# A change to a kernel

A Trainium2 kernel in raw Bass. Each change is traced through the code before it is run; then its result is given, and at the end why.

## The inputs

From the reference program:

~~~python
kernel_name = 'mk_vit_tower_d1_tok_img1024_r4_e381e9'
~~~

The reference program's inputs, by name, type and shape:

~~~text
x: float32 [64, 3, 96, 96]
L0_tok_W: float32 [256, 768]
L0_tok_b: float32 [256]
L0_tok_cls_token: float32 [1, 1, 256]
L0_tok_pos_embedding: float32 [1, 37, 256]
L0_attn_Wq: float32 [256, 1024]
L0_attn_bq: float32 [1024]
L0_attn_Wk: float32 [256, 1024]
L0_attn_bk: float32 [1024]
L0_attn_Wv: float32 [256, 1024]
L0_attn_bv: float32 [1024]
L0_attn_Wo: float32 [1024, 256]
L0_attn_bo: float32 [256]
L0_ffn_q_node_w: float32 [15, 256]
L0_ffn_q_node_b: float32 [15]
L0_ffn_q_w1: float32 [16, 256, 64]
L0_ffn_q_b1: float32 [16, 64]
L0_ffn_q_w2: float32 [16, 64, 256]
L0_ffn_q_b2: float32 [16, 256]
L0_ffn_k_node_w: float32 [15, 256]
L0_ffn_k_node_b: float32 [15]
L0_ffn_k_w1: float32 [16, 256, 64]
L0_ffn_k_b1: float32 [16, 64]
L0_ffn_k_w2: float32 [16, 64, 256]
L0_ffn_k_b2: float32 [16, 256]
L0_ffn_v_node_w: float32 [15, 256]
L0_ffn_v_node_b: float32 [15]
L0_ffn_v_w1: float32 [16, 256, 64]
L0_ffn_v_b1: float32 [16, 64]
L0_ffn_v_w2: float32 [16, 64, 256]
L0_ffn_v_b2: float32 [16, 256]
~~~

## The kernel

This version passes the check below. Parts that the changes do not touch are left out, as marked.

~~~python
import concourse.bass as bass
from concourse import mybir
from contextlib import ExitStack
import numpy as np
IMAGES, CHANNELS, SIDE, PATCH, D = 64, 3, 96, 16, 256
PATCHES = (SIDE // PATCH) ** 2
PER_TILE = 3
ROWS = PER_TILE * (PATCHES + 1) + 1
TILES = -(-IMAGES // PER_TILE)
GT = 4
GROUPS = -(-TILES // GT)
TAIL = TILES - GT * (GROUPS - 1)
W = GT * ROWS
KX = CHANNELS * PATCH * PATCH // 128
KD = D // 128
HEADS, HD = 16, 64
PAIRS = HEADS // 2
INNER = HEADS * HD
TREES, LEAVES, NODES, LEAF_W = 3, 16, 15, 64
LEAF_ROWS = TREES * LEAVES
EPS = 1e-5
B, PAIR = 64, 2
TOKENS = TILES * ROWS
BLOCKS = TOKENS // B + LEAVES
STEPS, STEP = BLOCKS // PAIR, PAIR * B
CHUNK = 3
CHUNKS = STEPS // CHUNK
NBLOCKS, NSTEPS, NCHUNKS = TREES * BLOCKS, TREES * STEPS, TREES * CHUNKS
SLOTS_PER_TREE = BLOCKS * B
UP_COLS = LEAF_W + 1
UP_PACK = KD * LEAF_W + 2
W1_TREE, W2_TREE = LEAVES * UP_PACK, LEAVES * D
ROUND = 1.5 * 2.0 ** 23
DIGIT, DIGITS = LEAVES.bit_length() - 1, CHUNK * PAIR
assert LEAVES == 1 << DIGIT and LEAVES ** DIGITS <= 2 ** 24
XHI, XLO = 0, GT * KX * ROWS
WT = 2 * GT * KX * ROWS
WQ = WT + 2 * KX * D
WSIZE = 2 * KD * INNER
WK, WV, WO = WQ + WSIZE, WQ + 2 * WSIZE, WQ + 3 * WSIZE
ARENA = WO + WSIZE
STAGE = 1024
PIECES, _at = [], 0
_HALVES = [(w, WSIZE // 2, half * STAGE, STAGE) for half in range(2) for w in (WV, WQ, WK, WO)]
for _dst, _size, _off, _n in [(WT, KX * D, 0, STAGE), (WT, KX * D, STAGE, KX * D - STAGE), *_HALVES]:
    PIECES.append((_at, _n, _dst, _size, _off))
    _at += _n
WT_PIECES = 2
HALF_PIECES = 4
SLOTS = 4
CONSTS = 4
CONSTS2 = 9
XS_BUFS, W_BUFS, XT_BUFS, H_BUFS, Y_BUFS = 10, 3, 3, 3, 3
PLACE = W1_TREE + W2_TREE
AT_XN = 0
AT_Q = AT_XN + PLACE
AT_K = AT_Q + PLACE
AT_XS = AT_K + PLACE
AT_W = AT_XS + XS_BUFS * D
AT_W2B = AT_W + -(-W_BUFS * PAIR * UP_PACK // 8) * 8
AT_XT = AT_W2B + W_BUFS * D
AT_H = AT_XT + XT_BUFS * KD * STEP
AT_Y = AT_H + H_BUFS * STEP
AT_SOFT = AT_Y + Y_BUFS * CHUNK * D
AT_PROBS = AT_SOFT + W
AT_PROBST = AT_PROBS + W
AT_W2 = AT_PROBST + TILES * ROWS
BEHIND = 2 * 2 * W + 2 * GT * D + 2 * GT * 2 * ROWS + 2 * 2 * W + 2 * KD * W
assert AT_W2 + W2_TREE <= ARENA + BEHIND and W1_TREE <= AT_W2 - AT_SOFT
assert PLACE >= TILES * D and AT_Q >= WT and AT_K <= WK and AT_XS <= WO
def build_program(nc, x, weights, pos, tok, ident, cols, bo, bv, mask, mask_bias, steer, prefix, node_w, thr, iota, w1, w2, out):
    f32, f32r, bf16, i32 = mybir.dt.float32, mybir.dt.float32r, mybir.dt.bfloat16, mybir.dt.int32
    ALU, ACT, AX = mybir.AluOpType, mybir.ActivationFunctionType, mybir.AxisListType
    R = ROWS
    TL, LR = TREES * TILES, LEAF_ROWS
    xs = [nc.dram_tensor(f"xs{t}", (SLOTS_PER_TREE, D), f32) for t in range(TREES)]
    ys = [nc.dram_tensor(f"ys{t}", (SLOTS_PER_TREE, D), f32) for t in range(TREES)]
    with ExitStack() as ctx:
        def sb(name, shape, dt=f32):
            return ctx.enter_context(nc.sbuf_tensor("sb_" + name, shape, dt))
        def sem(name):
            return ctx.enter_context(nc.semaphore(name))
        base = -(-nc.sbuf_base // 32) * 32
        arena = sb("arena", [128, ARENA], f32r)
        q_sb = sb("q_sb", [128, 2, W])
        k_sb = sb("k_sb", [128, 2, W])
# ... lines 87 to 89 left out
        xT = sb("xT", [128, 2, KD, W], f32r)
        def over(name, at, shape):
            return nc.alloc_sbuf_tensor_at("over_" + name, shape, f32, offset=base + 4 * at)
        xn_all = over("xn_all", AT_XN, [128, TILES, D])
        v_got = over("v_got", AT_XN, [128, TILES, D])
        q_got = over("q_got", AT_Q, [128, TILES, D])
        out_sb = over("out", AT_Q, [128, TILES, D])
        k_got = over("k_got", AT_K, [128, TILES, D])
        xs_sb = over("xs", AT_XS, [128, XS_BUFS, D])
        w1_sb = [over(f"w1_{t}", at, [128, W1_TREE]) for t, at in enumerate((AT_Q, AT_K, AT_SOFT))]
        w2_sb = [over(f"w2_{t}", at, [128, W2_TREE]) for t, at in enumerate((AT_Q + W1_TREE, AT_K + W1_TREE, AT_W2))]
        w_sb = over("w", AT_W, [128, W_BUFS, PAIR, UP_PACK])
        w2b_sb = over("w2b", AT_W2B, [128, W_BUFS, D])
        xsT = over("xsT", AT_XT, [128, XT_BUFS, KD, STEP])
        hid = over("hid", AT_H, [128, H_BUFS, PAIR, B])
        y_sb = over("y", AT_Y, [128, Y_BUFS, CHUNK, D])
        soft_in = over("soft_in", AT_SOFT, [R, W])
        probs = over("probs", AT_PROBS, [R, W])
        probsT = over("probsT", AT_PROBST, [R, TILES * R])
        bitsT = sb("bitsT", [128, W], bf16)
        x_raw = sb("x_raw", [128, GT, KX * R])
        h_all = sb("h_all", [128, TILES, D])
# ... lines 112 to 138 left out
        before = sb("before", [R, GT, LR])
        before_own = sb("before_own", [R, GT, LR])
        rank = sb("rank", [R, TILES, TREES])
        seen = sb("seen", [R, 2, LR])
        filled = sb("filled", [R, LR])
# ... lines 144 to 149 left out
        first_stage = h_all[:, GT:5 * GT, :].rearrange("p t n -> p (t n)")
        start_of = x_raw[0:R, 0, 0:TL].rearrange("p (e t) -> p e t", e=TREES)
        slots = x_raw[0:R, 1, 0:TL].bitcast(i32).rearrange("p (e t) -> p e t", e=TREES)
        leaf_sum = x_raw[0:1, 2, 0:NBLOCKS]
# ... lines 154 to 158 left out
        banks = [ctx.enter_context(nc.psum_tensor(f"bank{i}", [128, 512], f32)) for i in range(8)]
# ... lines 160 to 221 left out
        w_in = [sem(f"w_in{t}") for t in range(TREES)]
        w_staged = sem("w_staged")
# ... lines 224 to 247 left out
        def width(g):
            return GT if g < GROUPS - 1 else TAIL
        def part(at, size, low):
            return arena[:, at + low * size:at + (low + 1) * size]
        def tok_w(k, low):
            return part(WT, KX * D, low)[:, k * D:(k + 1) * D]
        def in_w(at, k, c, n, low):
            off = c // 512 * STAGE + k * 512 + c % 512
            return part(at, KD * INNER, low)[:, off:off + n]
        def out_w(at, c, m, n, low):
            return part(at, INNER // 128 * D, low)[:, c * D + m:c * D + m + n]
        def piece_dst(i, low):
            _, n, dst, size, off = PIECES[i]
            return part(dst, size, low)[:, off:off + n]
        def slot(i):
            n = PIECES[i][1]
            at = i % SLOTS
            return first_stage[:, at * STAGE:at * STAGE + n], staged[at], 16 * (i // SLOTS + 1)
        PRODUCTS = [(0, 0), (0, 1), (1, 0)]
        def tiles_of(g, lo, n):
            return slice(g * GT + lo, g * GT + lo + n)
        def flat(ap):
            return ap.rearrange("p t n -> p (t n)")
        def embed_bank(nt, tp):
            return ring[tp if nt == GT else 1]
        def v_bank(nt, quarter, tp):
            if nt == GT:
                return ring[tp]
            return wo_acc[1] if quarter >= 2 else ring[1 - quarter]
        def qk_banks(nt, j):
            if j == 0:
                return s_ps[0], s_ps[1]
            return (wo_acc[1], ring[1]) if nt < GT and j % 2 == 0 else (ring[0], ring[1])
        def late_pieces(g, j):
            return (7 + j - 2,) if g == 0 and 2 <= j <= 4 else ()
        def xn2_of(g):
            return xn2[:, 0:width(g), :] if g < GROUPS - 2 else xn_all[0:R, tiles_of(g, 0, width(g)), :]
        def queries_step(s):
            p = s - (TREES - 1) * STEPS - 6
            return p // 3 if 0 <= p < 3 * GROUPS and p % 3 == 0 else None
        def turn_banks(turns):
            return banks[6:8] if turns <= GROUPS else banks[0:2]
        def result_bank(g, half):
            return banks[5 + (2 * g + half) % 3]
        def turned_over(got, tiles, k):
            return got[:, tiles, k * R:(k + 1) * R]
        def load_leaves(engine, tree):
            found = []
            for c in range(CHUNKS):
                at = tree * CHUNKS + c
                found.append(nc.values_load(leaf_row[0:1, at:at + 1], engines=[engine], min_val=0, max_val=LEAVES ** DIGITS - 1,
                                            skip_runtime_bounds_check_because="digits are clamped before they are summed"))
            return found
        def leaf_of(words, i):
            word = words[i // DIGITS]
            return (word >> (DIGIT * (i % DIGITS))) & (LEAVES - 1)
        block = ctx.enter_context(nc.Block())
        @block.sync
        def _(sp):
            def load_x(g, half):
                sp.dma_start(x_raw[:, 2 * half:2 * half + 2, :],
                             x[tiles_of(g, 2 * half, 2), :, :].rearrange("t p n -> p t n")).then_inc(x_loaded[half], 16)
            def load_piece(i):
                at, n, _, _, _ = PIECES[i]
                dst, arrived, _ = slot(i)
                if i >= SLOTS:
                    sp.wait_ge(piece_lo, i + 1 - SLOTS)
                sp.dma_start(dst, weights[:, at:at + n]).then_inc(arrived, 16)
            load_x(0, 0)
            load_piece(0)
            load_piece(1)
            load_x(0, 1)
            for i in range(WT_PIECES, SLOTS):
                load_piece(i)
            for dst, src in ((pos_sb, pos), (xn[:, 0, :], tok), (id_sb, ident), (cols_sb, cols)):
                sp.dma_start(dst[:, :], src[:, :]).then_inc(consts, 16)
            for i in range(SLOTS, len(PIECES)):
                if i == 2 * SLOTS:
                    sp.wait_ge(x_lo, 2)
                    load_x(1, 0)
                    load_x(1, 1)
                load_piece(i)
                if i == SLOTS:
                    for dst, src in ((bo_sb[:, :], bo), (bv_sb[0:R, :], bv), (mask_sb[:, :], mask), (maskb_sb[:, :], mask_bias)):
                        sp.dma_start(dst, src[:, :]).then_inc(consts2, 16)
            for dst, src in ((steer_sb[:, :], steer), (prefix_sb[:, :, :].rearrange("p a r -> p (a r)"), prefix),
                             (node_sb[:, :, :].rearrange("p k n -> p (k n)"), node_w),
                             (thr_sb[:, :, :].rearrange("p a n -> p (a n)"), thr), (iota_sb[:, :], iota)):
                sp.dma_start(dst, src[:, :]).then_inc(consts2, 16)
            sp.wait_ge(prelude, 1)
            for t in range(TREES):
                sp.dma_start(xs[t][:, :].rearrange("(s p) d -> p s d", p=STEP),
                             xT2[:, 0, 0:D].unsqueeze(1).to_broadcast([128, STEPS, D])).then_inc(zeroed, 16)
            for g in range(2, GROUPS):
                sp.wait_ge(x_lo, 2 * g)
                load_x(g, 0)
                if g < GROUPS - 1:
                    load_x(g, 1)
            def load_weights(tree):
                sp.dma_start(w1_sb[tree][:, :], w1[tree, :, :]).then_inc(w_in[tree], 16)
                sp.dma_start(w2_sb[tree][0:UP_COLS, :], w2[tree, :, :]).then_inc(w_in[tree], 16)
            def load_tokens(i):
                tree, row = i // STEPS, i % STEPS * STEP
                if row == 0:
                    sp.wait_ge(scattered[tree], 16 * TILES)
                if i >= XS_BUFS:
                    sp.wait_ge(turned, i - XS_BUFS + 1)
                sp.dma_start(xs_sb[:, i % XS_BUFS, :], xs[tree][row:row + STEP, :]).then_inc(xs_in[i % XS_BUFS], 16)
            def store_block(i):
                tree, row = i // STEPS, i % STEPS * STEP
                c, at = divmod(i, CHUNK)
                sp.wait_ge(y_ready, i + 1)
                sp.dma_start(ys[tree][row:row + STEP, :], y_sb[:, c % Y_BUFS, at, :]).then_inc(y_out[c % Y_BUFS], 16)
            sp.wait_ge(tok_done, 2 * (GROUPS - 1) + TAIL // 2)
            sp.wait_ge(q_done, PAIRS * GROUPS)
            sp.wait_ge(k_done, PAIRS * GROUPS)
            load_weights(0)
            sp.wait_ge(wo_done, PAIRS * GROUPS)
            for tree in range(1, TREES):
                load_weights(tree)
            for i in range(XS_BUFS):
# ... lines 369 to 373 left out
            for g in range(GROUPS):
                nt = width(g)
                sp.wait_ge(out_ready, 2 * g + nt // 2)
                sp.dma_start(out[tiles_of(g, 0, nt), :, :].rearrange("t p n -> p t n"),
                             out_sb[0:R, tiles_of(g, 0, nt), :]).then_inc(stored, 16)
            sp.wait_ge(stored, 16 * GROUPS)
        @block.gpsimd
        def _(pool):
            nc.gpsimd.memset(xT2[:, 0, 0:D], 0.0).then_inc(prelude, 1)
            pool.wait_ge(consts2, 16 * CONSTS2)
            def add_bo(g):
                pool.wait_ge(xn_ready, g + 1)
                nt = width(g)
                h = h_all[0:R, tiles_of(g, 0, nt), :]
                nc.gpsimd.tensor_tensor(h, h, bo_sb[:, :].unsqueeze(1).to_broadcast([R, nt, D]), ALU.add).then_inc(bo_added, 1)
            def x_split_lo(g, half):
                pool.wait_ge(x_hi, 2 * g + half + 1)
                n = 2 * KX * R
                nc.gpsimd.tensor_tensor(arena[:, XLO + half * n:XLO + (half + 1) * n],
                                        flat(x_raw[:, 2 * half:2 * half + 2, :]),
                                        arena[:, XHI + half * n:XHI + (half + 1) * n].bitcast(f32),
                                        ALU.subtract).then_inc(x_lo, 1)
            def centre(dst, g):
                cut = tiles_of(g, 0, GT)
                return nc.gpsimd.tensor_tensor(dst, h_all[0:R, cut, :], mean2[:, cut].unsqueeze(2).to_broadcast([R, GT, D]),
                                               ALU.subtract)
            def scale(dst, g):
                return nc.gpsimd.tensor_tensor(dst, dst, rstd2[:, tiles_of(g, 0, GT)].unsqueeze(2).to_broadcast([R, GT, D]),
                                               ALU.mult)
            def normalise2(g):
                pool.wait_ge(rstd2_ready, g + 1)
                if g:
                    pool.wait_ge(t2_done, KD * g)
                if g == GROUPS - 2:
                    pool.wait_ge(tok_done, 2 * (GROUPS - 1) + TAIL // 2)
                dst = xn2_of(g)
                centre(dst, g).then_inc(centred, 1)
                pool.wait_ge(centred, g + 1)
                scale(dst, g).then_inc(xn2_ready, 1)
            def keep(g):
                pool.wait_ge(tok_done, 2 * (GROUPS - 1) + TAIL // 2)
                pool.wait_ge(rstd2_ready, g + 1)
                dst = xn_all[0:R, tiles_of(g, 0, GT), :]
                centre(dst, g).then_inc(kept_step, 1)
                pool.wait_ge(kept_step, g + 1)
                scale(dst, g).then_inc(xn_kept, 1)
# ... lines 420 to 429 left out
            normalise2(GROUPS - 2)
            pool.wait_ge(zeroed, 16 * TREES)
            pool.wait_ge(xn_kept, GROUPS - 2)
            pool.wait_ge(xn2_ready, GROUPS)
# ... lines 434 to 438 left out
            def gather(dst, tree, t, got):
                nc.gpsimd.indirect_dma_start(dst[0:R, t, :], None, ys[tree][:, :],
                                             bass.IndirectOffsetOnAxis(ap=slots[:, tree, t:t + 1], axis=0)).then_inc(got, 16)
            def stores_done(tree):
                done = CHUNKS * (tree + 1)
                for i in range(Y_BUFS):
                    pool.wait_ge(y_out[i], 16 * CHUNK * len(range(i, done, Y_BUFS)))
# ... lines 446 to 451 left out
            stores_done(2)
            pool.wait_ge(scattered[TREES - 1], 16 * TILES)
            for t in range(TILES):
                gather(v_got, 2, t, v_in[t // GT])
        @block.scalar
        def _(act):
            def split_hi(i):
                src, arrived, value = slot(i)
                act.wait_ge(arrived, value)
                nc.scalar.activation(piece_dst(i, 0), src, ACT.Copy).then_inc(piece_hi, 1)
            def x_split_hi(g, half):
                act.wait_ge(x_loaded[half], 16 * (g + 1))
                if g:
                    act.wait_ge(tok_done, 2 * g)
                n = 2 * KX * R
                nc.scalar.activation(arena[:, XHI + half * n:XHI + (half + 1) * n],
                                     flat(x_raw[:, 2 * half:2 * half + 2, :]), ACT.Copy).then_inc(x_hi, 1)
            def root(g, nt):
                act.wait_ge(var_ready, g + 1)
                nc.scalar.activation(std[:, 0:nt], mv[:, 0:nt, 1], ACT.Sqrt).then_inc(std_ready, 1)
            def transposed_hi(g, nt):
                for k in range(KD):
                    act.wait_ge(t_done, KD * g + k + 1)
                    nc.scalar.activation(xT[:, 0, k, 0:nt * R], ring[k][:, 0:nt * R], ACT.Copy).then_inc(xT_hi, 1)
            def q_evac(g, nt, j):
                act.wait_ge(q_done, PAIRS * g + j + 1)
                if j >= 2:
                    act.wait_ge(s_done, PAIRS * g + j - 1)
                nc.scalar.activation(q_sb[:, j % 2, 0:nt * R], qk_banks(nt, j)[0][:, 0:nt * R], ACT.Identity,
                                     bias=cols_sb[:, j:j + 1]).then_inc(q_ready, 1)
            def o_evac_hi(g, nt, j):
                if j >= 2:
                    act.wait_ge(wo_done, PAIRS * g + j - 1)
                act.wait_ge(o_done, PAIRS * g + j + 1)
                nc.scalar.activation(pairT[:, j % 2, 0, 0:nt * R], o_ps[:, 0:nt * R], ACT.Copy).then_inc(o_hi, 1)
            def root2(g):
                act.wait_ge(var2_ready, g + 1)
                cut = tiles_of(g, 0, width(g))
                nc.scalar.activation(std2[:, cut], var2[:, cut], ACT.Sqrt).then_inc(std2_ready, 1)
            def turned2(g, k):
                act.wait_ge(t2_done, KD * g + (k + 1 if g < GROUPS - 1 else KD))
                if g == 0 and k == 0:
                    act.wait_ge(zeroed, 16 * TREES)
                if g:
                    act.wait_ge(score_done, g)
                n = width(g) * R
                at = k * n if g == GROUPS - 1 else 0
                nc.scalar.activation(xT2[:, k, 0:n], side[:, at:at + n], ACT.Copy).then_inc(xT2_ready, 1)
# ... lines 500 to 531 left out
            root2(GROUPS - 1)
            turned2(GROUPS - 1, 0)
            turned2(GROUPS - 1, 1)
            def relu(i):
                act.wait_ge(up_done, i + 1)
                if i == 0:
                    act.wait_ge(ones_set, 1)
                if i >= H_BUFS:
                    act.wait_ge(down_done, i - H_BUFS + 1)
                for h in range(PAIR):
                    rows = slice(h * LEAF_W, (h + 1) * LEAF_W)
                    last = nc.scalar.activation(hid[0:LEAF_W, i % H_BUFS, h, :], hid_ps[i % 2][rows, 0:B], ACT.Relu,
                                                bias=w_sb[rows, i % W_BUFS, h, KD * LEAF_W:KD * LEAF_W + 1])
                last.then_inc(hid_ready, 1)
            def y_copy(i):
                c, at = divmod(i, CHUNK)
                act.wait_ge(down_done, i + 1)
                if at == 0 and c >= Y_BUFS:
                    act.wait_ge(y_out[c % Y_BUFS], 16 * CHUNK * (c // Y_BUFS))
                nc.scalar.activation(y_sb[:, c % Y_BUFS, at, :], down_ps[i % 2][:, 0:D], ACT.Copy).then_inc(y_ready, 1)
            def second_half(got, g, turns):
                act.wait_ge(qk_turned, turns)
                n = width(g) * R
                nc.scalar.activation(turned_over(got, tiles_of(g, 0, width(g)), 1),
                                     turn_banks(turns)[1][:, 0:n].rearrange("p (t r) -> p t r", r=R), ACT.Copy).then_inc(qkT1_ready, 1)
            def exps(g):
                act.wait_ge(max_ready, g + 1)
                if g:
                    act.wait_ge(pt_done, g)
                for t in range(width(g)):
                    last = nc.scalar.activation(probs[:, t * R:(t + 1) * R], soft_in[:, t * R:(t + 1) * R], ACT.Exp,
                                                bias=neg_max[:, t:t + 1], accum_out=row_sum[:, g * GT + t:g * GT + t + 1])
                last.then_inc(exp_ready, 1)
            def probs_out(g):
                act.wait_ge(pt_done, g + 1)
                n = width(g) * R
                nc.scalar.activation(probsT[:, g * GT * R:g * GT * R + n], banks[4][0:R, 0:n], ACT.Copy).then_inc(pt_ready, 1)
# ... lines 569 to 586 left out
        def _(dve):
            def split_lo(i):
                src, _, _ = slot(i)
                dve.wait_ge(piece_hi, i + 1)
                nc.vector.tensor_tensor(piece_dst(i, 1), src, piece_dst(i, 0).bitcast(f32),
                                        ALU.subtract).then_inc(piece_lo, 1)
            def x_split_lo(g, half):
                dve.wait_ge(x_hi, 2 * g + half + 1)
                n = 2 * KX * R
                nc.vector.tensor_tensor(arena[:, XLO + half * n:XLO + (half + 1) * n],
                                        flat(x_raw[:, 2 * half:2 * half + 2, :]),
                                        arena[:, XHI + half * n:XHI + (half + 1) * n].bitcast(f32),
                                        ALU.subtract).then_inc(x_lo, 1)
            def embed(g, nt, tp):
                dve.wait_ge(tok_done, 2 * g + tp + 1)
                nc.vector.tensor_tensor(h_all[0:R, tiles_of(g, 2 * tp, 2), :],
                                        embed_bank(nt, tp)[0:R, :].rearrange("p (t n) -> p t n", t=2),
                                        pos_sb[:, :].unsqueeze(1).to_broadcast([R, 2, D]), ALU.add).then_inc(h_ready, 1)
            def half_moments(g, tp):
                dve.wait_ge(h_ready, 2 * g + tp + 1)
                nc.vector.memset(bearer[:, tp:tp + 1], 0.0)
                for t in (2 * tp, 2 * tp + 1):
                    last = nc.vector.bn_stats(stats[:, t, :], flat(h_all[0:R, tiles_of(g, t, 1), :]))
                last.then_inc(stat_step, 1)
            def moments(g, nt):
                if g:
                    for tp in range(nt // 2):
                        half_moments(g, tp)
                dve.wait_ge(stat_step, 4 * g + nt // 2)
                nc.vector.memset(bearer[:, 2:3], 0.0)
                for t in range(nt):
                    last = nc.vector.bn_aggr(mv[:, t, :], stats[:, t, :])
                last.then_inc(stat_step, 1)
                dve.wait_ge(stat_step, 4 * g + nt // 2 + 1)
                nc.vector.tensor_scalar(mv[:, 0:nt, 1], mv[:, 0:nt, 1], EPS, None, ALU.add).then_inc(var_ready, 1)
            def normalise(g, nt):
                dve.wait_ge(std_ready, g + 1)
                nc.vector.reciprocal(rstd[:, 0:nt], std[:, 0:nt]).then_inc(stat_step, 1)
                dve.wait_ge(stat_step, 4 * g + nt // 2 + 2)
                if g:
                    dve.wait_ge(t_done, KD * g)
                for t in range(nt):
                    last = nc.vector.tensor_scalar(xn[:, t, :], flat(h_all[0:R, tiles_of(g, t, 1), :]),
                                                   mv[:, t, 0:1], rstd[:, t:t + 1], ALU.subtract, ALU.mult)
                last.then_inc(xn_ready, 1)
            def transposed_lo(g, nt):
                for k in range(KD):
                    dve.wait_ge(xT_hi, KD * g + k + 1)
                    nc.vector.tensor_tensor(xT[:, 1, k, 0:nt * R], ring[k][:, 0:nt * R],
                                            xT[:, 0, k, 0:nt * R].bitcast(f32), ALU.subtract).then_inc(xT_lo, 1)
            def v_evac(g, nt, quarter, tp):
                if quarter >= 2:
                    dve.wait_ge(o_done, PAIRS * g + 2 * quarter - 2)
                dve.wait_ge(v_done, PAIRS * g + nt // 2 * quarter + tp + 1)
                nc.vector.tensor_tensor(v_sb[0:R, quarter % 2, 2 * tp:2 * tp + 2, :],
                                        v_bank(nt, quarter, tp)[0:R, :].rearrange("p (t n) -> p t n", t=2),
                                        bv_sb[0:R, quarter * D:(quarter + 1) * D].unsqueeze(1).to_broadcast([R, 2, D]),
                                        ALU.add).then_inc(v_ready, 1)
            def k_evac(g, nt, j):
                dve.wait_ge(k_done, PAIRS * g + j + 1)
                if j >= 2:
                    dve.wait_ge(s_done, PAIRS * g + j - 1)
                nc.vector.tensor_scalar(k_sb[:, j % 2, 0:nt * R], qk_banks(nt, j)[1][:, 0:nt * R],
                                        cols_sb[:, PAIRS + j:PAIRS + j + 1], None, ALU.add).then_inc(k_ready, 1)
            def s_evac(g, nt, j):
                if j >= 2:
                    dve.wait_ge(o_done, PAIRS * g + j - 1)
                dve.wait_ge(s_done, PAIRS * g + j + 1)
                for half in range(2):
                    nc.vector.tensor_tensor(s_sb[0:R, j % 2, 0:nt, half * R:(half + 1) * R],
                                            s_ps[half][0:R, 0:nt * R].rearrange("p (t r) -> p t r", r=R),
                                            mask_sb[:, :].unsqueeze(1).to_broadcast([R, nt, R]), ALU.mult).then_inc(s_ready, 1)
            def o_evac_lo(g, nt, j):
                dve.wait_ge(o_hi, PAIRS * g + j + 1)
                nc.vector.tensor_tensor(pairT[:, j % 2, 1, 0:nt * R], o_ps[:, 0:nt * R],
                                        pairT[:, j % 2, 0, 0:nt * R].bitcast(f32), ALU.subtract).then_inc(o_lo, 1)
            def residual(g, nt):
                dve.wait_ge(wo_done, PAIRS * (g + 1))
                dve.wait_ge(bo_added, g + 1)
                for tp in range(nt // 2):
                    h = h_all[0:R, tiles_of(g, 2 * tp, 2), :]
                    nc.vector.tensor_tensor(h, wo_acc[tp][0:R, :].rearrange("p (t n) -> p t n", t=2), h, ALU.add).then_inc(h2_ready, 1)
# ... lines 669 to 683 left out
            def invert2(g):
                cut = tiles_of(g, 0, width(g))
                dve.wait_ge(std2_ready, g + 1)
                nc.vector.reciprocal(rstd2[:, cut], std2[:, cut]).then_inc(rstd2_ready, 1)
            def route_bits(g):
                n = width(g) * R
                dve.wait_ge(score_done, g + 1)
                if g:
                    dve.wait_ge(count_done, g)
                nc.vector.tensor_scalar(bitsT[:, 0:n], side[:, 0:n], cols_sb[:, 2 * PAIRS:2 * PAIRS + 1], 0.0,
                                        ALU.add, ALU.is_ge).then_inc(bits_ready, 1)
            def choose(g):
                nt = width(g)
                dve.wait_ge(count_done, g + 1)
                nc.vector.tensor_tensor(chosen[:, tiles_of(g, 0, nt), :], side[0:R, 0:nt * LR].rearrange("p (t l) -> p t l", l=LR),
                                        thr_sb[:, 0:1, :].to_broadcast([R, nt, LR]), ALU.is_ge).then_inc(chosen_ready, 1)
# ... lines 700 to 797 left out
            def step(last, n):
                last.then_inc(sort_step, 1)
                dve.wait_ge(sort_step, n)
# ... lines 801 to 806 left out
            n = 5
            for tree in range(TREES):
                leaves = slice(tree * LEAVES, (tree + 1) * LEAVES)
                step(nc.vector.tensor_tensor(start_own, chosen[:, :, leaves],
                                             starts[:, leaves].unsqueeze(1).to_broadcast([R, TILES, LEAVES]), ALU.mult), n + 1)
                step(nc.vector.tensor_reduce(start_of[:, tree, :], start_own, AX.X, ALU.add), n + 2)
                nc.vector.tensor_tensor(slots[:, tree, :], start_of[:, tree, :], rank[:, :, tree], ALU.add).then_inc(slots_ready, 1)
                row = slice(tree * BLOCKS, (tree + 1) * BLOCKS)
                step(nc.vector.tensor_tensor(past, ends[0:1, leaves].unsqueeze(1).to_broadcast([1, BLOCKS, LEAVES]),
                                             iota_sb[:, 0:BLOCKS].unsqueeze(2).to_broadcast([1, BLOCKS, LEAVES]), ALU.is_le), n + 3)
                step(nc.vector.tensor_reduce(leaf_sum[:, row], past, AX.X, ALU.add), n + 4)
                step(nc.vector.scalar_tensor_tensor(leaf_digit[:, row], leaf_sum[:, row], LEAVES - 1.0,
                                                    iota_sb[:, BLOCKS:2 * BLOCKS], ALU.min, ALU.mult), n + 5)
                chunks = slice(tree * CHUNKS, (tree + 1) * CHUNKS)
# ... lines 821 to 824 left out
            def tokens_copy(i):
                dve.wait_ge(turned, i + 1)
                if i >= XT_BUFS:
                    dve.wait_ge(up_done, i - XT_BUFS + 1)
                nc.vector.tensor_copy(xsT[:, i % XT_BUFS, :, :].rearrange("p k b -> p (k b)"),
                                      turned_ps[i % 2][:, 0:KD * STEP]).then_inc(xsT_ready, 1)
            nc.vector.memset(hid[LEAF_W:UP_COLS, :, :, :], 1.0).then_inc(ones_set, 1)
            dve.wait_ge(leaf_ready, TREES)
            words = [word for tree in range(TREES) for word in load_leaves(dve.engine, tree)]
            def stage_weights(i):
                tree = i // STEPS
                if i % STEPS == 0:
                    dve.wait_ge(w_in[tree], 32)
                if i >= W_BUFS:
                    dve.wait_ge(down_done, i - W_BUFS + 1)
                leaves = [leaf_of(words, PAIR * i + h) for h in range(PAIR)]
                for h in range(PAIR):
                    nc.vector.tensor_copy(w_sb[:, i % W_BUFS, h, :], w1_sb[tree][:, bass.ds(leaves[h] * UP_PACK, UP_PACK)]
                                          ).then_inc(w_staged, 1)
                nc.vector.tensor_copy(w2b_sb[0:UP_COLS, i % W_BUFS, :], w2_sb[tree][0:UP_COLS, bass.ds(leaves[1] * D, D)]
                                      ).then_inc(w_staged, 1)
            def first_half(got, g, turns):
                dve.wait_ge(qk_turned, turns)
                n = width(g) * R
                nc.vector.tensor_copy(turned_over(got, tiles_of(g, 0, width(g)), 0),
                                      turn_banks(turns)[0][:, 0:n].rearrange("p (t r) -> p t r", r=R)).then_inc(qkT0_ready, 1)
            def softmax_in(g):
                nt = width(g)
                dve.wait_ge(att_done, g + 1)
                if g:
# ... lines 855 to 864 left out
            def invert_sums(g):
                cut = tiles_of(g, 0, width(g))
                dve.wait_ge(exp_ready, g + 1)
                nc.vector.reciprocal(row_inv[:, cut], row_sum[:, cut]).then_inc(inv_ready, 1)
# ... lines 869 to 899 left out
        def _(pe):
# ... lines 901 to 914 left out
            def turn(g, nt):
                pe.wait_ge(xn_ready, g + 1)
                for k in range(KD):
                    for t in range(nt):
                        last = nc.tensor.transpose(ring[k][:, t * R:(t + 1) * R], xn[:, t, k * 128:(k + 1) * 128],
                                                   id_sb[0:R, 0:R])
                    last.then_inc(t_done, 1)
# ... lines 922 to 941 left out
            def project(nt, j, which, at, done):
                bank = qk_banks(nt, j)[which]
                n = 0
                for k in range(KD):
                    for a, b in PRODUCTS:
                        last = nc.tensor.matmul(bank[:, 0:nt * R], in_w(at, k, 128 * j, 128, a),
                                                xT[:, b, k, 0:nt * R], start=(n == 0), stop=(n == 5))
                        n += 1
                last.then_inc(done, 1)
# ... lines 951 to 999 left out
            def node_scores(g):
                if g == 0:
                    pe.wait_ge(consts2, 16 * CONSTS2)
                n = width(g) * R
                pe.wait_ge(xT2_ready, KD * (g + 1))
                if g:
                    pe.wait_ge(bits_ready, g)
                for k in range(KD):
                    last = nc.tensor.matmul(side[:, 0:n], node_sb[:, k, :], xT2[:, k, 0:n], start=(k == 0), stop=(k == KD - 1))
                last.then_inc(score_done, 1)
            def path_counts(g):
                pe.wait_ge(bits_ready, g + 1)
                for t in range(width(g)):
                    last = nc.tensor.matmul(side[0:R, t * LR:(t + 1) * LR], bitsT[:, t * R:(t + 1) * R], steer_sb[:, :],
                                            start=True, stop=True, skip_group_check=True)
                last.then_inc(count_done, 1)
            def tokens_before(g):
                nt = width(g)
                pe.wait_ge(chosen_ready, g + 1)
                nc.tensor.matmul(side[0:R, 0:nt * LR], prefix_sb[:, 0, :], flat(chosen[:, tiles_of(g, 0, nt), :]),
                                 start=True, stop=False, skip_group_check=True)
                for t in range(nt):
                    for to in [*range(t + 1, nt), GT]:
                        last = nc.tensor.matmul(side[0:R, to * LR:(to + 1) * LR], prefix_sb[:, 1, :], chosen[:, g * GT + t, :],
                                                start=False, stop=(t == nt - 1), skip_group_check=True)
                last.then_inc(before_done, 1)
# ... lines 1026 to 1119 left out
            def turn_tokens(i):
                pe.wait_ge(xs_in[i % XS_BUFS], 16 * (i // XS_BUFS + 1))
                if i >= 2:
                    pe.wait_ge(xsT_ready, i - 1)
                for k in range(KD):
                    last = nc.tensor.transpose(turned_ps[i % 2][:, k * STEP:(k + 1) * STEP],
                                               xs_sb[:, i % XS_BUFS, k * 128:(k + 1) * 128], id_sb[:, :])
                last.then_inc(turned, 1)
            def up(i):
                pe.wait_ge(xsT_ready, i + 1)
                pe.wait_ge(w_staged, 3 * i + 2)
                if i >= 2:
                    pe.wait_ge(hid_ready, i - 1)
                for k in range(KD):
                    for h in range(PAIR):
                        last = nc.tensor.matmul(hid_ps[i % 2][h * LEAF_W:(h + 1) * LEAF_W, 0:B],
                                                w_sb[:, i % W_BUFS, h, k * LEAF_W:(k + 1) * LEAF_W],
                                                xsT[:, i % XT_BUFS, k, h * B:(h + 1) * B], start=(k == 0), stop=(k == KD - 1),
                                                skip_group_check=True)
                last.then_inc(up_done, 1)
            def keep_running(n):
                for _ in range(n):
                    nc.tensor.matmul(o_ps[:, 0:KD * 128], node_sb[:, 0, :], node_sb[:, :, :].rearrange("p k n -> p (k n)"),
                                     start=True, stop=True)
            keep_running(24)
            pe.wait_ge(leaf_ready, TREES)
            words = []
            for tree in range(TREES):
                words += load_leaves(pe.engine, tree)
                keep_running(4)
            keep_running(22)
            def down(i):
                tree = i // STEPS
                if i % STEPS == 0:
                    pe.wait_ge(w_in[tree], 32)
                leaf = leaf_of(words, PAIR * i)
                pe.wait_ge(hid_ready, i + 1)
                pe.wait_ge(w_staged, 3 * i + 3)
                if i >= 2:
                    pe.wait_ge(y_ready, i - 1)
                nc.tensor.matmul(down_ps[i % 2][0:B, 0:D], hid[0:UP_COLS, i % H_BUFS, 0, :],
                                 w2_sb[tree][0:UP_COLS, bass.ds(leaf * D, D)], start=True, stop=True, skip_group_check=True)
                nc.tensor.matmul(down_ps[i % 2][B:STEP, 0:D], hid[0:UP_COLS, i % H_BUFS, 1, :],
                                 w2b_sb[0:UP_COLS, i % W_BUFS, :], start=True, stop=True, skip_group_check=True
                                 ).then_inc(down_done, 1)
            def turn_rows(got, g, turns):
                for k in range(KD):
                    for t in range(width(g)):
                        last = nc.tensor.transpose(turn_banks(turns)[k][:, t * R:(t + 1) * R],
                                                   got[0:R, g * GT + t, k * 128:(k + 1) * 128], id_sb[0:R, 0:R])
                last.then_inc(qk_turned, 1)
            def turn_queries(g):
                pe.wait_ge(q_in[g], 16 * width(g))
                if g:
                    pe.wait_ge(qkT0_ready, g)
                    pe.wait_ge(qkT1_ready, g)
                turn_rows(q_got, g, g + 1)
            def turn_keys(g):
                pe.wait_ge(k_in[g], 16 * width(g))
                if g == 0:
                    pe.wait_ge(y_ready, NSTEPS)
                pe.wait_ge(qkT0_ready, GROUPS + g)
                pe.wait_ge(qkT1_ready, GROUPS + g)
                turn_rows(k_got, g, GROUPS + g + 1)
            def attend(g):
                pe.wait_ge(qkT0_ready, GROUPS + g + 1)
                pe.wait_ge(qkT1_ready, GROUPS + g + 1)
                for t in range(width(g)):
                    for k in range(KD):
                        last = nc.tensor.matmul(banks[2 + g % 2][0:R, t * R:(t + 1) * R], turned_over(q_got, g * GT + t, k),
                                                turned_over(k_got, g * GT + t, k), start=(k == 0), stop=(k == KD - 1),
                                                skip_group_check=True)
                last.then_inc(att_done, 1)
            def turn_probs(g):
                pe.wait_ge(exp_ready, g + 1)
                if g:
                    pe.wait_ge(pt_ready, g)
                for t in range(width(g)):
                    last = nc.tensor.transpose(banks[4][0:R, t * R:(t + 1) * R], probs[:, t * R:(t + 1) * R], id_sb[0:R, 0:R])
                last.then_inc(pt_done, 1)
            def weigh(g):
                pe.wait_ge(pt_ready, g + 1)
                pe.wait_ge(v_in[g], 16 * width(g))
                for t in range(width(g)):
                    if t % 2 == 0 and 2 * g + t // 2 >= 3:
                        pe.wait_ge(out_ready, 2 * g + t // 2 - 2)
                    at = g * GT + t
                    last = nc.tensor.matmul(result_bank(g, t // 2)[0:R, t % 2 * D:(t % 2 + 1) * D],
                                            probsT[:, at * R:(at + 1) * R], v_got[0:R, at, :], start=True, stop=True,
                                            skip_group_check=True)
                    if t % 2:
                        last.then_inc(av_done, 1)
# ... lines 1212 to 1233 left out
def launch_arrays(i):
    f = np.float32
    x = np.zeros((TILES * PER_TILE,) + i["x"].shape[1:], f)
    x[:IMAGES] = i["x"]
    n = SIDE // PATCH
    x = x.reshape(TILES, PER_TILE, CHANNELS, n, PATCH, n, PATCH).transpose(0, 2, 4, 6, 1, 3, 5)
    x = x.reshape(TILES, KX, 128, PER_TILE * PATCHES).transpose(0, 2, 1, 3)
    xt = np.zeros((TILES, 128, KX, ROWS), f)
    xt[..., :PER_TILE * PATCHES] = x
    def chunks(w):
        return w.reshape(-1, 128, w.shape[1]).transpose(1, 0, 2).reshape(128, -1)
    def by_halves(w):
        return w.reshape(KD, 128, 2, 512).transpose(1, 2, 0, 3).reshape(128, -1)
    def padded(w, rows):
        return np.concatenate([w, np.zeros((rows - w.shape[0],) + w.shape[1:], w.dtype)])
    trees = "qkv"
    mats = {WT: chunks(i["L0_tok_W"].T), WQ: by_halves(i["L0_attn_Wq"]), WK: by_halves(i["L0_attn_Wk"]),
            WV: by_halves(i["L0_attn_Wv"]), WO: chunks(i["L0_attn_Wo"])}
    weights = np.concatenate([mats[dst][:, off:off + width] for _, width, dst, _, off in PIECES], 1)
    node_w = np.concatenate([padded(i[f"L0_ffn_{t}_node_w"], LEAVES) for t in trees])
    patch_rows, real = PER_TILE * PATCHES, PER_TILE * (PATCHES + 1)
    p = i["L0_tok_pos_embedding"][0]
    pos = np.zeros((2, ROWS, D), f)
    pos[0, :patch_rows] = np.tile(p[1:], (PER_TILE, 1))
    pos[0, patch_rows:real] = p[0]
    pos[1, :patch_rows] = i["L0_tok_b"]
    pos[1, patch_rows:real] = i["L0_tok_cls_token"][0, 0]
    image = np.concatenate([np.arange(patch_rows) // PATCHES, np.arange(ROWS - patch_rows)])
    same = image[:, None] == image[None, :]
    node_b = np.full((128,), -1.0, f)
    for t, c in enumerate(trees):
        node_b[LEAVES * t:LEAVES * t + NODES] = i[f"L0_ffn_{c}_node_b"]
    steer = np.zeros((128, LEAF_ROWS), f)
    thr = np.ones((2, LEAF_ROWS), f)
    thr[1, ::LEAVES] = 0.0
    for t in range(TREES):
        for leaf in range(LEAVES):
            node, rights = leaf + NODES, 0
            while node:
                parent = (node - 1) // 2
                right = node == 2 * parent + 2
                rights += right
                steer[LEAVES * t + parent, LEAVES * t + leaf] = 1.0 if right else -1.0
                node = parent
            thr[0, LEAVES * t + leaf] = rights
    cols = np.stack([*i["L0_attn_bq"].reshape(PAIRS, 128), *i["L0_attn_bk"].reshape(PAIRS, 128), node_b], 1)
    up = np.zeros((TREES, 128, LEAVES, UP_PACK), f)
    w2 = np.zeros((TREES, UP_COLS, LEAVES, D), f)
    for t, c in enumerate(trees):
        w1 = i[f"L0_ffn_{c}_w1"].reshape(LEAVES, KD, 128, LEAF_W)
        for k in range(KD):
            up[t, :, :, k * LEAF_W:(k + 1) * LEAF_W] = w1[:, k].transpose(1, 0, 2)
        up[t, :, :, KD * LEAF_W] = np.tile(i[f"L0_ffn_{c}_b1"].T, (PAIR, 1))
        w2[t, :LEAF_W] = i[f"L0_ffn_{c}_w2"].transpose(1, 0, 2)
        w2[t, LEAF_W] = i[f"L0_ffn_{c}_b2"]
    bf = mybir.dt.np(mybir.dt.bfloat16)
    prefix = np.stack([np.triu(np.ones((ROWS, ROWS), f), 1), np.ones((ROWS, ROWS), f)], 1)
    return dict(
        x=xt.reshape(TILES, 128, -1), weights=weights, pos=pos[0], tok=pos[1], ident=np.eye(128, dtype=f), cols=cols.astype(f),
        bo=np.tile(i["L0_attn_bo"], (ROWS, 1)), bv=np.tile(i["L0_attn_bv"], (ROWS, 1)),
        mask=np.where(same, f(HD ** -0.5), f(0)), mask_bias=np.where(same, f(0), f(-1e30)),
        steer=steer.astype(bf), prefix=prefix.reshape(ROWS, -1).astype(bf), node_w=chunks(padded(node_w, 128).T),
        thr=np.tile(thr.reshape(1, -1), (ROWS, 1)), iota=np.concatenate([B * np.arange(BLOCKS, dtype=f), np.tile(f(LEAVES) ** np.arange(DIGITS, dtype=f), CHUNKS)]).reshape(1, -1),
        w1=up.reshape(TREES, 128, -1), w2=w2.reshape(TREES, UP_COLS, -1))
def kernel(**inputs):
    import concourse.bacc as bacc
    from concourse.bass_utils import run_bass_kernel_spmd
    arrays = {k: np.ascontiguousarray(v) for k, v in launch_arrays({k: np.asarray(v) for k, v in inputs.items()}).items()}
    nc = bacc.Bacc("TRN2", target_bir_lowering=False, num_devices=1)
    args = {k: nc.dram_tensor(k, a.shape, mybir.dt.from_np(a.dtype), kind="ExternalInput").ap() for k, a in arrays.items()}
    out = nc.dram_tensor("out", (TILES, ROWS, D), mybir.dt.float32, kind="ExternalOutput").ap()
    build_program(nc, *args.values(), out)
    got = run_bass_kernel_spmd(nc, [arrays], core_ids=[0]).results[0]["out"]
    patch_rows, real = PER_TILE * PATCHES, PER_TILE * (PATCHES + 1)
    patches = got[:, :patch_rows].reshape(TILES * PER_TILE, PATCHES, D)
    return np.concatenate([got[:, patch_rows:real].reshape(TILES * PER_TILE, 1, D), patches], 1)[:IMAGES]
~~~

## The check

Each version is built for the chip and then run in the instruction-level simulator with its race detector on. The run must end, and the outputs must be finite and agree with the reference within bounds. A version can fail by a data race, a semaphore race, a deadlock, NaN or inf, wrong values, a read of memory that it has not written, or a refusal by the build. The simulator fills memory that was never written with NaN and refuses most reads of bytes that still belong to an earlier tile.

## Change 1, to the kernel above

~~~diff
--- before.py
+++ after.py
@@ -29,7 +29,8 @@
 SLOTS_PER_TREE = BLOCKS * B
 UP_COLS = LEAF_W + 1
 UP_PACK = KD * LEAF_W + 2
-W1_TREE, W2_TREE = LEAVES * UP_PACK, LEAVES * D
+LEAF_PACK = UP_PACK + D
+W_TREE = LEAVES * LEAF_PACK
 ROUND = 1.5 * 2.0 ** 23
 DIGIT, DIGITS = LEAVES.bit_length() - 1, CHUNK * PAIR
 assert LEAVES == 1 << DIGIT and LEAVES ** DIGITS <= 2 ** 24
@@ -51,22 +52,21 @@
 CONSTS = 4
 CONSTS2 = 9
 XS_BUFS, W_BUFS, XT_BUFS, H_BUFS, Y_BUFS = 10, 3, 3, 3, 3
-PLACE = W1_TREE + W2_TREE
+PLACE = W_TREE
 AT_XN = 0
 AT_Q = AT_XN + PLACE
 AT_K = AT_Q + PLACE
 AT_XS = AT_K + PLACE
 AT_W = AT_XS + XS_BUFS * D
-AT_W2B = AT_W + -(-W_BUFS * PAIR * UP_PACK // 8) * 8
-AT_XT = AT_W2B + W_BUFS * D
+AT_WB = AT_W + -(-W_BUFS * UP_PACK // 8) * 8
+AT_XT = AT_WB + -(-W_BUFS * LEAF_PACK // 8) * 8
 AT_H = AT_XT + XT_BUFS * KD * STEP
 AT_Y = AT_H + H_BUFS * STEP
 AT_SOFT = AT_Y + Y_BUFS * CHUNK * D
 AT_PROBS = AT_SOFT + W
 AT_PROBST = AT_PROBS + W
-AT_W2 = AT_PROBST + TILES * ROWS
 BEHIND = 2 * 2 * W + 2 * GT * D + 2 * GT * 2 * ROWS + 2 * 2 * W + 2 * KD * W
-assert AT_W2 + W2_TREE <= ARENA + BEHIND and W1_TREE <= AT_W2 - AT_SOFT
+assert max(AT_SOFT + W_TREE, AT_PROBST + TILES * ROWS) <= ARENA + BEHIND
 assert PLACE >= TILES * D and AT_Q >= WT and AT_K <= WK and AT_XS <= WO
 def build_program(nc, x, weights, pos, tok, ident, cols, bo, bv, mask, mask_bias, steer, prefix, node_w, thr, iota, w1, w2, out):
     f32, f32r, bf16, i32 = mybir.dt.float32, mybir.dt.float32r, mybir.dt.bfloat16, mybir.dt.int32
@@ -96,10 +96,9 @@
         out_sb = over("out", AT_Q, [128, TILES, D])
         k_got = over("k_got", AT_K, [128, TILES, D])
         xs_sb = over("xs", AT_XS, [128, XS_BUFS, D])
-        w1_sb = [over(f"w1_{t}", at, [128, W1_TREE]) for t, at in enumerate((AT_Q, AT_K, AT_SOFT))]
-        w2_sb = [over(f"w2_{t}", at, [128, W2_TREE]) for t, at in enumerate((AT_Q + W1_TREE, AT_K + W1_TREE, AT_W2))]
-        w_sb = over("w", AT_W, [128, W_BUFS, PAIR, UP_PACK])
-        w2b_sb = over("w2b", AT_W2B, [128, W_BUFS, D])
+        leaf_sb = [over(f"leaf_{t}", at, [128, LEAVES, LEAF_PACK]) for t, at in enumerate((AT_Q, AT_K, AT_SOFT))]
+        w_sb = over("w", AT_W, [128, W_BUFS, UP_PACK])
+        wb_sb = over("wb", AT_WB, [128, W_BUFS, LEAF_PACK])
         xsT = over("xsT", AT_XT, [128, XT_BUFS, KD, STEP])
         hid = over("hid", AT_H, [128, H_BUFS, PAIR, B])
         y_sb = over("y", AT_Y, [128, Y_BUFS, CHUNK, D])
@@ -344,8 +343,9 @@
                 if g < GROUPS - 1:
                     load_x(g, 1)
             def load_weights(tree):
-                sp.dma_start(w1_sb[tree][:, :], w1[tree, :, :]).then_inc(w_in[tree], 16)
-                sp.dma_start(w2_sb[tree][0:UP_COLS, :], w2[tree, :, :]).then_inc(w_in[tree], 16)
+                sp.dma_start(leaf_sb[tree][:, :, 0:UP_PACK], w1[tree, :, :].rearrange("p (l n) -> p l n", l=LEAVES)).then_inc(w_in[tree], 16)
+                sp.dma_start(leaf_sb[tree][0:UP_COLS, :, UP_PACK:LEAF_PACK],
+                             w2[tree, :, :].rearrange("p (l n) -> p l n", l=LEAVES)).then_inc(w_in[tree], 16)
             def load_tokens(i):
                 tree, row = i // STEPS, i % STEPS * STEP
                 if row == 0:
@@ -538,10 +538,10 @@
                     act.wait_ge(ones_set, 1)
                 if i >= H_BUFS:
                     act.wait_ge(down_done, i - H_BUFS + 1)
-                for h in range(PAIR):
+                for h, staged_w in enumerate((w_sb, wb_sb)):
                     rows = slice(h * LEAF_W, (h + 1) * LEAF_W)
                     last = nc.scalar.activation(hid[0:LEAF_W, i % H_BUFS, h, :], hid_ps[i % 2][rows, 0:B], ACT.Relu,
-                                                bias=w_sb[rows, i % W_BUFS, h, KD * LEAF_W:KD * LEAF_W + 1])
+                                                bias=staged_w[rows, i % W_BUFS, KD * LEAF_W:KD * LEAF_W + 1])
                 last.then_inc(hid_ready, 1)
             def y_copy(i):
                 c, at = divmod(i, CHUNK)
@@ -838,11 +838,9 @@
                 if i >= W_BUFS:
                     dve.wait_ge(down_done, i - W_BUFS + 1)
                 leaves = [leaf_of(words, PAIR * i + h) for h in range(PAIR)]
-                for h in range(PAIR):
-                    nc.vector.tensor_copy(w_sb[:, i % W_BUFS, h, :], w1_sb[tree][:, bass.ds(leaves[h] * UP_PACK, UP_PACK)]
-                                          ).then_inc(w_staged, 1)
-                nc.vector.tensor_copy(w2b_sb[0:UP_COLS, i % W_BUFS, :], w2_sb[tree][0:UP_COLS, bass.ds(leaves[1] * D, D)]
-                                      ).then_inc(w_staged, 1)
+                packs = leaf_sb[tree][:, :, :].rearrange("p l n -> p (l n)")
+                nc.vector.tensor_copy(w_sb[:, i % W_BUFS, :], packs[:, bass.ds(leaves[0] * LEAF_PACK, UP_PACK)]).then_inc(w_staged, 1)
+                nc.vector.tensor_copy(wb_sb[:, i % W_BUFS, :], packs[:, bass.ds(leaves[1] * LEAF_PACK, LEAF_PACK)]).then_inc(w_staged, 1)
             def first_half(got, g, turns):
                 dve.wait_ge(qk_turned, turns)
                 n = width(g) * R
@@ -1127,13 +1125,13 @@
                 last.then_inc(turned, 1)
             def up(i):
                 pe.wait_ge(xsT_ready, i + 1)
-                pe.wait_ge(w_staged, 3 * i + 2)
+                pe.wait_ge(w_staged, 2 * i + 2)
                 if i >= 2:
                     pe.wait_ge(hid_ready, i - 1)
                 for k in range(KD):
-                    for h in range(PAIR):
+                    for h, staged_w in enumerate((w_sb, wb_sb)):
                         last = nc.tensor.matmul(hid_ps[i % 2][h * LEAF_W:(h + 1) * LEAF_W, 0:B],
-                                                w_sb[:, i % W_BUFS, h, k * LEAF_W:(k + 1) * LEAF_W],
+                                                staged_w[:, i % W_BUFS, k * LEAF_W:(k + 1) * LEAF_W],
                                                 xsT[:, i % XT_BUFS, k, h * B:(h + 1) * B], start=(k == 0), stop=(k == KD - 1),
                                                 skip_group_check=True)
                 last.then_inc(up_done, 1)
@@ -1154,13 +1152,13 @@
                     pe.wait_ge(w_in[tree], 32)
                 leaf = leaf_of(words, PAIR * i)
                 pe.wait_ge(hid_ready, i + 1)
-                pe.wait_ge(w_staged, 3 * i + 3)
                 if i >= 2:
                     pe.wait_ge(y_ready, i - 1)
                 nc.tensor.matmul(down_ps[i % 2][0:B, 0:D], hid[0:UP_COLS, i % H_BUFS, 0, :],
-                                 w2_sb[tree][0:UP_COLS, bass.ds(leaf * D, D)], start=True, stop=True, skip_group_check=True)
+                                 leaf_sb[tree][0:UP_COLS, :, :].rearrange("p l n -> p (l n)")[:, bass.ds(leaf * LEAF_PACK + UP_PACK, D)],
+                                 start=True, stop=True, skip_group_check=True)
                 nc.tensor.matmul(down_ps[i % 2][B:STEP, 0:D], hid[0:UP_COLS, i % H_BUFS, 1, :],
-                                 w2b_sb[0:UP_COLS, i % W_BUFS, :], start=True, stop=True, skip_group_check=True
+                                 wb_sb[0:UP_COLS, i % W_BUFS, UP_PACK:LEAF_PACK], start=True, stop=True, skip_group_check=True
                                  ).then_inc(down_done, 1)
             def turn_rows(got, g, turns):
                 for k in range(KD):
~~~

### Trace

1. Hunks, in order.
 - Constants: `W1_TREE, W2_TREE` become `LEAF_PACK` and `W_TREE`.
 - Layout: `AT_W2B` becomes `AT_WB`, `AT_W2` goes, the assert on `ARENA + BEHIND` is rewritten.
 - Tensors: `w1_sb`/`w2_sb` merge into `leaf_sb[t]`, [128, 16, LEAF_PACK]. `w_sb` keeps the first block's W1 pack, and `wb_sb` holds W1 and W2 of the second block.
 - `load_weights`: two DMAs into interleaved columns, W2 into rows `0:UP_COLS`.
 - `relu`: the bias comes from `w_sb` or `wb_sb`.
 - `stage_weights`: three copies become two, the second over all 128 partitions and all LEAF_PACK columns.
 - `up`: waits for `2 * i + 2`, with new lhsT names.
 - `down`: the wait on `w_staged` goes, and the rhs slices are new.

2. Numbers. ROWS = 112, TILES = 22, W = 448, UP_PACK = 130, LEAF_PACK = 386, W_TREE = 16 * 386 = 6176, equal to the old 2080 + 4096. WT = 5376, WQ = 8448, WK = 12544, WV = 16640, WO = 20736, ARENA = 24832. AT_Q = 6176, AT_K = 12352, AT_XS = 18528, AT_W = 21088, AT_WB = 21088 + 392 = 21480, AT_XT = 21480 + 1160 = 22640, as before. AT_H = 23408, AT_Y = 23792, AT_SOFT = 26096. BEHIND = 9216, so the limit is 34048. AT_SOFT + 6176 = 32272 and AT_PROBST + 2464 = 29456, so the assert holds.

3. Semaphore counts. Does `2 * i + 2` match? Each trip makes two increments on `w_staged`, both from the vector queue: i = 0 gives 2, i = 13 gives 28, i = 80 gives 162. `up(i)` therefore waits for both copies of step i. No `3 * i` wait is left in the printed code. The `w_in` wait of 32 still matches two DMAs of 16, and both increments are needed for it.

4. Is `down` still ordered after the copy to `wb_sb`? It waits `hid_ready >= i + 1`; `relu(i)` waits `up_done >= i + 1`; `up(i)` waits `w_staged >= 2 * i + 2`. The chain covers both copies.
 Slot reuse: at i = 3 `stage_weights` waits `down_done >= 1`, after `down(0)` read `wb_sb` slot 0. `down(0)` itself followed `relu(0)` and `up(0)`, so their reads of slot 0 are over too. This closes.

5. Operand limits. The largest dynamic slice on the vector engine is 15 * 386 + 386 = 6176, and on PE 15 * 386 + 130 + 256 = 6176, both exactly at the row's end. Elements are fp32, so starts are aligned. The output is 256 columns, within a bank. The `rearrange("p l n -> p (l n)")` is contiguous, and slicing partitions 0:65 keeps dim 0 stepping one row. The bias for h = 1 is `wb_sb[64:128, slot, 128:129]`, copied from a column of `leaf_sb` which the W1 DMA fills on all 128 partitions. No misfit.

6. DMA shapes. The W1 destination is [128][16][130] with a row step of 386; the source is viewed the same way. The last dim is contiguous, and steps stay inside a partition. About 2048 runs over 16 engines is far below 65,535. W2 has 65 partitions, so k = 13 by the divisor rule the Trainium skill gives for engine choice in its DMA page; the full 16 still arrives, and the wait is for 32.

7. Does tree 2's new footprint meet live data? It is columns 26096 to 32272. By the terms of BEHIND, after `q_sb` and `k_sb`, the order suggests `v_sb` at 26624..28672, the score buffer at 28672..30464, `pairT` at 30464..32256, `xT` from 32256. The declarations in the middle are left out; the sizes fit the terms. The load waits `q_done`, `k_done`, then `wo_done >= PAIRS * GROUPS`, by which the attention products that read these buffers are over. No overlap in time is visible.

8. Who writes what the wide copy reads? The copy is `packs[:, bass.ds(leaves[1] * LEAF_PACK, LEAF_PACK)]` on all 128 partitions. The second DMA writes only `leaf_sb[tree][0:UP_COLS, :, UP_PACK:LEAF_PACK]`, rows 0 to 64. Rows 65 to 127 of columns 130 to 386 of every leaf have no writer under the name `leaf_sb`. The old copy cut both sides to `0:UP_COLS`, so it never touched such rows. Do older bytes lie there?
 - Tree 0 (6176..12352): the arena's WT and WQ, written by `piece_dst` on 128 partitions. Finite leftovers.
 - Tree 1 (12352..18528): WQ's tail, WK and part of WV, also written on 128 partitions. Finite leftovers.
 These would not change results, since `down` reads `wb_sb[0:UP_COLS, ...]` and `up` reads W1 columns only.

9. Tree 2, leaf by leaf. Leaf 0's W2 part is 26226..26482, within `k_sb`, which `k_evac` writes on all partitions over 448 columns per slot. Leaf 1's part is 26612..26868 and enters `v_sb` at 26624. The printed writer is `nc.vector.tensor_tensor(v_sb[0:R, quarter % 2, ...` with R = 112, so rows 112 to 127 are not written. `s_evac` likewise writes `s_sb[0:R, ...]`. Leaf 10's part, 30086..30342, is the last wholly in `s_sb`; leaf 11's, from 30472, is in `pairT`, written on 128 partitions. So leaves 1 to 10 expose 16 rows with no writer.

10. Could another printed write have filled rows 112 to 127 there? `soft_in`, `probs` and `probsT` have R partitions and come later. `y_sb` ends at 26096. The W1 DMA of tree 2 fills 130 columns of each leaf, not the W2 gap. Left-out lines may hold a memset, but none is printed, and neither buffer needs those rows for its printed uses.

11. Is the exposed leaf certain to be chosen? Tree 2 covers i = 54 to 80. `leaves[1]` belongs to the odd blocks of the 54 sorted blocks. Leaf numbers climb with the block number and clamp at 15, so with tokens spread over leaves some odd block has a leaf in 1 to 10. The copy then reads the memory's initial NaN on partitions 112 to 127. It is harmless for the product, as `down` stops at row 64, but the check refuses a read of memory not written.

12. Weighing. Semaphores, bounds, layout and slot reuse close (steps 3 to 7). The remaining fault is the widened staging copy, which for tree 2 reads W2 columns on rows that neither DMA nor the printed earlier buffers wrote. It depends on no schedule, only on the left-out lines not filling those rows. The values kept for the output would stay right, so the expected first failure is the unwritten read in `stage_weights` during the third tree.

Verdict before the run: it reads memory that it has not written, or goes out of bounds (chance of passing: 17 in 100).

### Result

The version read memory that it had not written, or went out of bounds.

~~~text
RuntimeError: Attempt to read data for sbuf tensor over_leaf_0_55 (id: 19) accessed memory that's potentially conflicting with
  - sb_arena (line 80, 
~~~

## Trying a fix

Step 8 found it. `over_leaf_0` is tree 0's `leaf_sb`; its unwritten rows still belong to `sb_arena`, allocated at line 80; the rest is cut. The refusal thus precedes step 12's third tree. Writing every row through the padded second DMA mends all trees and keeps two copies.

~~~diff
--- before.py
+++ after.py
@@ -345,5 +345,5 @@
             def load_weights(tree):
                 sp.dma_start(leaf_sb[tree][:, :, 0:UP_PACK], w1[tree, :, :].rearrange("p (l n) -> p l n", l=LEAVES)).then_inc(w_in[tree], 16)
-                sp.dma_start(leaf_sb[tree][0:UP_COLS, :, UP_PACK:LEAF_PACK],
+                sp.dma_start(leaf_sb[tree][:, :, UP_PACK:LEAF_PACK],
                              w2[tree, :, :].rearrange("p (l n) -> p l n", l=LEAVES)).then_inc(w_in[tree], 16)
             def load_tokens(i):
@@ -1277,5 +1277,5 @@
     cols = np.stack([*i["L0_attn_bq"].reshape(PAIRS, 128), *i["L0_attn_bk"].reshape(PAIRS, 128), node_b], 1)
     up = np.zeros((TREES, 128, LEAVES, UP_PACK), f)
-    w2 = np.zeros((TREES, UP_COLS, LEAVES, D), f)
+    w2 = np.zeros((TREES, 128, LEAVES, D), f)
     for t, c in enumerate(trees):
         w1 = i[f"L0_ffn_{c}_w1"].reshape(LEAVES, KD, 128, LEAF_W)
@@ -1293,5 +1293,5 @@
         steer=steer.astype(bf), prefix=prefix.reshape(ROWS, -1).astype(bf), node_w=chunks(padded(node_w, 128).T),
         thr=np.tile(thr.reshape(1, -1), (ROWS, 1)), iota=np.concatenate([B * np.arange(BLOCKS, dtype=f), np.tile(f(LEAVES) ** np.arange(DIGITS, dtype=f), CHUNKS)]).reshape(1, -1),
-        w1=up.reshape(TREES, 128, -1), w2=w2.reshape(TREES, UP_COLS, -1))
+        w1=up.reshape(TREES, 128, -1), w2=w2.reshape(TREES, 128, -1))
 def kernel(**inputs):
     import concourse.bacc as bacc
~~~

The two DMAs now fill all 386 columns of each leaf on 128 partitions, so both staging copies read only bytes written under `leaf_sb`. Padding rows hold zeros, and `down` still stops at row 64. SBUF totals and the count of 32 stay. The wider write reaches rows 65 to 127 of older buffers, but the same waits precede it. The main risk is a later fault hidden by this early refusal, perhaps in left-out lines. Chance of passing: 88 in 100.

The patched version passed the check.

The run confirms the patch for all three trees in the simulator; it was not run on a chip. It cures the fault for the check: every row that the wide copy reads is now written under `leaf_sb`, and no wait is added. It keeps both staging copies and gives up the compact `w2`, whose rows grow from 65 to 128, the 63 new ones zero. The three edits were tested only together.

## Why change 1 failed

The rule is the check's own: most reads of bytes that still belong to an earlier tile are refused, whatever finite value they hold and whether or not a result uses them. Before the change the W2 copy was cut to `0:UP_COLS` on both sides, so it read only rows that its DMA had written. By the code, `down` on a chip would still have used only `wb_sb[0:UP_COLS, ...]`.

On a chip. Only the checker objects to this; by the code and the pages no harm to the result on a chip follows (not run).

The trace in hindsight. Step 8 decided it, by finding the rows without a writer under `leaf_sb`, but it then set trees 0 and 1 aside as "Finite leftovers" without applying the check's rule on bytes of an earlier tile.

Steps 9 and 11 count only rows that no printed line had ever written. Under the check's rule the W2 columns of all 16 leaves of each tree expose 63 rows, 65 to 127, so no particular leaf has to be chosen. Step 12's "during the third tree" is false, as the refusal came in the first. Also false there is "only on the left-out lines not filling those rows": a fill under an older name would not help, as tree 0's rows, which the printed `arena` writes had filled, were refused.

The initial NaN of step 11 was never reached. Steps 7, 9 and 10 rested on guessed placement or left-out lines. The layout and semaphore numbers recount correctly, and the patched version leaves them as they are.

To carry over. When two buffers with different partition counts are merged and one copy takes both, check that the load fills every row the copy reads; under this check, most reads of bytes that still belong to an earlier tensor are refused even if they are finite and no result uses them.
